# A change to a kernel

A Trainium2 kernel in Tile. Each change is traced through the code before it is run; then its result is given, and at the end why.

## The inputs

From the reference program:

~~~python
kernel_name = 'mk_sandwich_d1_jaxref_r4_06d1b7'
~~~

The reference program's inputs, by name, type and shape:

~~~text
L0_attn_x: float32 [8, 512, 256]
L0_attn_in_proj_w: float32 [1024, 256]
L0_attn_conv_w: float32 [512, 1, 4]
L0_attn_conv_b: float32 [512]
L0_attn_x_proj_w: float32 [33, 512]
L0_attn_dt_proj_w: float32 [512, 1]
L0_attn_dt_proj_b: float32 [512]
L0_attn_A_log: float32 [512, 16]
L0_attn_D: float32 [512]
L0_attn_out_proj_w: float32 [256, 512]
L0_ffn_Wq: float32 [16, 256, 64]
L0_ffn_Wk: float32 [16, 256, 64]
L0_ffn_Wv: float32 [16, 8, 256, 64]
L0_ffn_Wo: float32 [16, 8, 64, 256]
L0_ffn_Wsel_v: float32 [16, 8, 256]
L0_ffn_Wsel_o: float32 [16, 8, 256]
L0_ffn_ln1_g: float32 [256]
L0_ffn_ln1_b: float32 [256]
L0_ffn_ln2_g: float32 [256]
L0_ffn_ln2_b: float32 [256]
L0_ffn_W1: float32 [256, 1024]
L0_ffn_b1: float32 [1024]
L0_ffn_W2: float32 [1024, 256]
L0_ffn_b2: float32 [256]
~~~

## The kernel

This version passes the check below. Parts that the changes do not touch are left out, as marked.

~~~python
import heapq
import math
from contextlib import ExitStack
import concourse.bass as bass
import concourse.tile as tile
from concourse import mybir
from concourse._compat import with_exitstack
from concourse.masks import make_identity
F32 = mybir.dt.float32
AF = mybir.ActivationFunctionType
ALU = mybir.AluOpType
AX = mybir.AxisListType
PSUM = bass.MemoryType.PSUM
P = 128
B, S, D = 8, 512, 256
ND = D // P
NT = S // P
DI, NS, KC = 512, 16, 4
NC = DI // P
NG = 2
H, HP, E, F = 16, 64, 8, 1024
NF = F // P
NROT, BASE = 32, 10000.0
EPS = 1e-5
X0 = 6.5
S0 = 0.99849881774
FAR = 1e30
LEAST = 0.5
NET, FIRST = -9, 0.2
NS_PER_COL = {"tensor_tensor_scan": 2.2, "reciprocal": 6.4, "bn_stats": 1.5}
MANUAL = {mybir.EngineType.PE, mybir.EngineType.DVE, mybir.EngineType.Activation, mybir.EngineType.Pool}
CW, CB, DTB, DD, AL = 0, 4, 5, 6, 7
NCH = AL + NS
class _Norm:
    def __init__(self, nc, vector, const, pool):
        self.nc, self.vector, self.pool = nc, vector, pool
        self.power = const.tile([P, NT], F32, name="minus_half")
        nc.gpsimd.memset(self.power, -0.5)
    def __call__(self, out, rows):
        nc, vector, n = self.nc, self.vector, len(rows)
        st = self.pool.tile([P, n, 6], F32, tag="ln_st", name="ln_st")
        mv = self.pool.tile([P, n, 2], F32, tag="ln_mv", name="ln_mv")
        rs = self.pool.tile([P, n], F32, tag="ln_rs", name="ln_rs")
        for i, r in enumerate(rows):
            vector.bn_stats(st[:, i, :], r)
            vector.bn_aggr(mv[:, i, :], st[:, i, :])
            yield 0.0
        vector.tensor_scalar(rs, mv[:, :, 1], EPS, None, ALU.add)
        nc.gpsimd.tensor_tensor(rs, rs, self.power[:, :n], ALU.pow)
        yield 1.5
        for i, r in enumerate(rows):
            vector.tensor_scalar(
                out[:, i, :], r, mv[:, i, 0:1], rs[:, i : i + 1], ALU.subtract, ALU.mult
            )
            yield 0.1
class _Order:
    def __init__(self):
        self.now, self.n, self.queue, self.rest = 0.0, 0, [], []
        self.here, self.vec = 0.0, 0.0
    def pe(self, us):
        self.now += us
        self.here = self.now
    def vector(self, us):
        self.vec = max(self.vec, self.here) + us
    def after(self, us, do):
        heapq.heappush(self.queue, (self.here + us, self.n, do))
        self.n += 1
    def then(self, us, do):
        heapq.heappush(self.queue, (max(self.here, self.vec) + us, self.n, do))
        self.n += 1
    def start(self, parts, rank, us=0.0):
        self.rest.append([self.here + us, rank, parts])
    def _part(self, r, at):
        self.here, vec = at, self.vec
        wait = next(r[2], None)
        if wait is None:
            self.rest.remove(r)
        else:
            r[0] = max(self.here, self.vec if self.vec > vec else 0.0) + wait
    def run(self, until=None):
        while until is None or not until():
            due = self.queue[0][0] if self.queue else self.now + FAR
            most = min(due, self.now)
            ready = [r for r in self.rest if r[0] <= most]
            if ready and self.vec < most - LEAST + 1e-6:
                r = min(ready, key=lambda r: r[1])
                self._part(r, max(r[0], self.vec))
            elif due <= self.now:
                self.here = due
                heapq.heappop(self.queue)[2]()
            else:
                self.here = self.now
                if until is None:
                    return
                times = [max(r[0], self.vec + LEAST) for r in self.rest] + [due]
                self.now = self.here = min(times)
class _Vector:
    def __init__(self, engine, order):
        self.engine, self.order = engine, order
    def __getattr__(self, name):
        def traced(*args, **kw):
            cols = max(math.prod(a.shape[1:]) for a in args if hasattr(a, "shape"))
            self.order.vector(0.1 + NS_PER_COL.get(name, 1.13) * 1e-3 * cols)
            return getattr(self.engine, name)(*args, **kw)
        return traced
@with_exitstack
def kernel_body(
# ... lines 108 to 126 left out
):
    nc = tc.nc
    const = ctx.enter_context(tc.tile_pool(name="const", bufs=1))
    small = ctx.enter_context(tc.tile_pool(name="small", bufs=3))
    ident = const.tile([P, P], F32, name="ident")
    make_identity(nc, ident)
    order_of = _Order()
    vector = _Vector(nc.vector, order_of)
    norm = _Norm(nc, vector, const, small)
    args = (x, m_in, m_chan, m_x, m_dt, m_out, wqk, wv, wo, wsel, w1, b1, w2, rows, rope, turn)
    _layers(tc, ident, order_of, vector, norm, *args, out)
def _layers(
    tc, ident, order_of, vector, norm, x, m_in, m_chan, m_x, m_dt, m_out, wqk, wv, wo, wsel, w1,
    b1, w2, rows, rope, turn, out,
):
    nc = tc.nc
    with ExitStack() as ctx:
        pool = lambda name, bufs, **kw: ctx.enter_context(tc.tile_pool(name=name, bufs=bufs, **kw))
        const = pool("const1", 1)
        wpool = pool("weights", 2)
        seq = pool("seq", 2)
        big = pool("big", 7)
        half = pool("half", 5)
        work = pool("work", 2)
        one = pool("one", 1)
        step = pool("step", 2)
        small = pool("small1", 4)
        psum = pool("psum", 3, space=PSUM)
        psum_a = pool("psum_a", 1, space=PSUM)
        x1_d = [tc.dram_tile([P, NT, D], F32, name=f"x1_d_{b}") for b in range(B)]
        go_d = [tc.dram_tile([H * E, S], F32, name=f"go_d_{b}") for b in range(B)]
        bc_d = [tc.dram_tile([2 * NS + 1, S], F32, name=f"bc_d_{b}") for b in range(B)]
        sz_d = [tc.dram_tile([NC // 2, P, 2, S], F32, name=f"sz_d_{b}") for b in range(B)]
        wqk_d = [tc.dram_tile([P, 2, ND, P], F32, name=f"wqk_d_{i}") for i in range(H // 2)]
        chan = const.tile([P, NC, NCH], F32, name="chan")
        w_x = const.tile([P, NC, 2 * NS + 1], F32, name="w_x")
        w_dt = const.tile([P, NC], F32, name="w_dt")
        decay = const.tile([P, NC, NS], F32, name="decay")
        w_sel = const.tile([P, ND, 2 * H * E], F32, name="w_sel")
        angle = const.tile([P, 2, 1, S], F32, name="angle")
        sign = const.tile([P, 1], F32, name="sign")
        b1_t = const.tile([P, NF], F32, name="b1_t")
        rows_t = const.tile([P, 4, D], F32, name="rows_t")
        g1, o1, g2, o2 = (rows_t[:, i : i + 1, :].to_broadcast([P, NT, D]) for i in range(4))
        order = const.tile([P, E], F32, name="order")
        for e in range(E):
            nc.gpsimd.memset(order[:, e : e + 1], float(E - e))
        def first_constants():
            nc.sync.dma_start(out=chan, in_=m_chan)
            nc.sync.dma_start(out=w_x, in_=m_x)
            nc.sync.dma_start(out=w_dt, in_=m_dt.rearrange("o (m p) -> p (o m)", p=P))
            nc.scalar.activation(decay, chan[:, :, AL : AL + NS], AF.Exp)
            nc.scalar.mul(decay, decay, -1.0)
        def later_constants():
            nc.sync.dma_start(out=w_sel, in_=wsel)
            nc.sync.dma_start(out=angle[:, :, 0, :], in_=rope)
            half_turn = half.tile([P, P], F32, tag="half", name="half_turn")
            nc.sync.dma_start(out=half_turn, in_=turn)
            nc.sync.dma_start(out=b1_t, in_=b1)
            nc.sync.dma_start(
                out=rows_t.rearrange("p r d -> p (r d)"),
                in_=rows[:, : 4 * D].to_broadcast([P, 4 * D]),
            )
            yield 8.0
            vector.tensor_reduce(sign, half_turn, AX.X, ALU.add)
            vector.tensor_scalar(angle[:, 1, 0, :], angle[:, 1, 0, :], sign, None, ALU.mult)
            for i in range(H // 2):
                w = wpool.tile([P, 2, ND, P], F32, tag="wqk", name=f"wqk_s_{i}")
                nc.sync.dma_start(out=w, in_=wqk[i])
                yield 6.0
                nc.scalar.mul(w[:, 0], w[:, 0], HP**-0.5)
                nc.sync.dma_start(out=wqk_d[i], in_=w)
        def banks(name):
            return psum.tile([P, 2, S], F32, tag="mm", name=name)
        def to_features(to, frm, name):
            ps = banks(f"ps_tr_{name}")
            for c in range(ND):
                for t in range(NT):
                    nc.tensor.transpose(ps[:, c, bass.ts(t, P)], frm[:, t, bass.ts(c, P)], ident)
            nc.scalar.copy(to, ps)
        das = [const.tile([P, NG, S], F32, name=f"da_{i}") for i in range(2)]
        for da in das:
            nc.gpsimd.memset(da[:, :, 0:1], 0.0)
        n = NT * 2 * H
        state = {}
        pe, after, then = order_of.pe, order_of.after, order_of.then
        def front(b):
            while b > 1 and not (b - 2 in gated and (b < 3 or b - 3 in finished)):
                yield 1.0
            xin = big.tile([P, NT, D], F32, tag="big", name=f"xin_{b}")
            nc.sync.dma_start(out=xin, in_=x[b].rearrange("(t p) d -> p t d", p=P))
            xn = big.tile([P, NT, D], F32, tag="big", name=f"xn_m_{b}")
            yield 5.0
            yield from norm(xn, [xin[:, t, :] for t in range(NT)])
            xt = one.tile([P, ND, S], F32, tag="xt_m", name=f"xt_m_{b}")
            to_features(xt, xn, f"m_{b}")
            pe(1.05)
            yield 1.2
            def project(m):
                w = wpool.tile([P, ND, 2 * P], F32, tag="w_m", name=f"w_in_{b}_{m}")
                nc.sync.dma_start(out=w, in_=m_in[:, :, m * P : (m + 2) * P])
                ps = banks(f"ps_in_{b}_{m}")
                for i in range(2):
                    for c in range(ND):
                        nc.tensor.matmul(
                            ps[:, i, :], lhsT=w[:, c, bass.ts(i, P)], rhs=xt[:, c, :],
                            start=(c == 0), stop=(c == ND - 1),
                        )
                pe(3.42)
                return ps
            def gate():
                for m in range(0, NC, 2):
                    ps = project(NC + m)
                    sz = big.tile([P, 2, S], F32, tag="big", name=f"sz_{b}_{m}")
                    nc.scalar.activation(sz, ps, AF.Silu)
                    nc.sync.dma_start(out=sz_d[b][m // 2], in_=sz)
                    yield 1.5
            raw = []
            for m in range(0, NC, 2):
                ps = project(m)
                raw.append(big.tile([P, 2, S], F32, tag="big", name=f"raw_{b}_{m}"))
                nc.scalar.copy(raw[-1], ps)
                yield 1.2
            while b == 1 and 0 not in through:
                yield 1.0
            xs = []
            for m in range(NC):
                if m % 2 == 0:
                    xs.append(big.tile([P, 2, S], F32, tag="big", name=f"xs_{b}_{m}"))
                src, to = raw[m // 2][:, m % 2, :], xs[-1][:, m % 2, :]
                tap = lambda k: chan[:, m, CW + k : CW + k + 1]
                vector.tensor_scalar(
                    to, src, tap(KC - 1), chan[:, m, CB : CB + 1], ALU.mult, ALU.add
                )
                for k in range(KC - 1):
                    yield 0.0
                    late = KC - 1 - k
                    vector.scalar_tensor_tensor(
                        to[:, late:], src[:, : S - late], tap(k), to[:, late:], ALU.mult, ALU.add
                    )
                yield 0.0
            yield 0.1
            for xc in xs:
                nc.scalar.activation(xc, xc, AF.Silu)
            yield 3.6
            px = banks(f"ps_x_{b}")
            for m in range(NC):
                nc.tensor.matmul(
                    px[: 2 * NS + 1, 0, :], lhsT=w_x[:, m, :], rhs=xs[m // 2][:, m % 2, :],
                    start=(m == 0), stop=(m == NC - 1),
                )
            pe(3.42)
            bcd = half.tile([2 * NS + 1, S], F32, tag="half", name=f"bcd_{b}")
            nc.scalar.copy(bcd, px[: 2 * NS + 1, 0, :])
            nc.sync.dma_start(out=bc_d[b], in_=bcd)
            row = half.tile([P, S], F32, tag="half", name=f"row_{b}")
            nc.sync.dma_start(
                out=row, in_=bc_d[b][2 * NS : 2 * NS + 1, :].to_broadcast([P, S])
            )
            yield 1.0
            if b:
                yield from gate()
            yield 2.0
            us, lns = [], []
            for m in range(0, NC, 2):
                u = big.tile([P, 2, S], F32, tag="big", name=f"u_{b}_{m}")
                for i in range(2):
                    nc.scalar.activation(u[:, i, :], row, AF.Abs, **step_size(m + i))
                yield 1.4
                nc.scalar.activation(u, u, AF.Exp, scale=-1.0)
                us.append(u)
                yield 1.1
            for u in us:
                m = 2 * len(lns)
                ln = big.tile([P, 2, S], F32, tag="big", name=f"ln_{b}_{m}")
                lns.append(ln)
                nc.scalar.activation(ln, u, AF.Ln, bias=1.0)
                yield 2.4
                for i in range(2):
                    w = half.tile([P, S], F32, tag="half", name=f"w_{b}_{m + i}")
# ... lines 307 to 311 left out
                yield 0.0
            prepared[b] = xs, lns, row
            if b == 0:
                yield 9.0
                yield from gate()
        def step_size(m):
            return dict(scale=w_dt[:, m : m + 1], bias=chan[:, m, DTB : DTB + 1])
        def mamba(b):
            while b not in prepared or (b and b - 1 not in scanned):
                yield 0.5
            xs, lns, row = prepared[b]
            dt = one.tile([P, NC, S], F32, tag="dt", name=f"dt_{b}")
            dtx = one.tile([P, NC, S], F32, tag="dtx", name=f"dtx_{b}")
            for m in range(NC):
                nc.scalar.activation(dt[:, m, :], row, AF.Relu, **step_size(m))
                if m % 2:
                    yield 1.0
            for m in range(0, NC, 2):
                two = slice(m, m + 2)
                vector.tensor_tensor(dt[:, two], dt[:, two], lns[m // 2], ALU.add)
                yield 0.0
                vector.tensor_tensor(dtx[:, two], dt[:, two], xs[m // 2], ALU.mult)
                yield 0.1
            while b and b - 1 not in through:
                yield 0.5
            xc = one.tile([P, NC, S], F32, tag="xc", name=f"xc_{b}")
            for m in range(NC):
                nc.scalar.mul(xc[:, m, :], xs[m // 2][:, m % 2, :], chan[:, m, DD : DD + 1])
            def decays(k):
                g, m = k // NC * NG, k % NC
                for j in range(NG):
                    nc.scalar.activation(
                        das[k % 2][:, j, 1:S], dt[:, m, 1:S], AF.Exp,
                        scale=decay[:, m, g + j : g + j + 1],
                    )
            def add(k, h, j):
                nc.gpsimd.dma_start(out=xc[:, k % NC, :], in_=h[:, j, :], accum_op=ALU.add)
            scanning.add(b)
            if b + 1 < B:
                order_of.start(front(b + 1), 2 * b - 1 if b else FIRST)
                order_of.start(mamba(b + 1), 2 * (b + 1))
            steps = NS // NG * NC
            decays(0)
            hs = {}
            for k in range(steps):
                g, m = k // NC * NG, k % NC
                if m == 0:
                    bt = step.tile([P, NG, S], F32, tag="bt", name=f"bt_{b}_{g}")
                    ct = step.tile([P, NG, S], F32, tag="ct", name=f"ct_{b}_{g}")
                    for to, r in ((bt, g), (ct, NS + g)):
                        nc.sync.dma_start(
                            out=to.rearrange("p n s -> p (n s)"),
                            in_=bc_d[b][r : r + NG, :].rearrange("n s -> (n s)").unsqueeze(0)
                            .to_broadcast([P, NG * S]),
                        )
                h = hs[k] = step.tile([P, NG, S], F32, tag="h", bufs=4, name=f"h_{b}_{k}")
                vector.tensor_tensor(
                    h, bt, dtx[:, m : m + 1, :].to_broadcast([P, NG, S]), ALU.mult
                )
                if k + 1 < steps:
                    decays(k + 1)
                yield 0.0
                flat = h.rearrange("p n s -> p (n s)")
                vector.tensor_tensor_scan(
                    flat, das[k % 2].rearrange("p n s -> p (n s)"), flat, 0.0, ALU.mult, ALU.add
                )
                if k:
                    add(k - 1, hs[k - 1], 0)
                if k > 1:
                    add(k - 2, hs.pop(k - 2), 1)
                yield 0.0
                vector.tensor_tensor(h, h, ct, ALU.mult)
                yield 0.0
            add(steps - 1, hs[steps - 1], 0)
            add(steps - 2, hs[steps - 2], 1)
            scanned.add(b)
            while 0 < b < B - 1 and b + 1 not in prepared:
                yield 0.5
            sz = []
            for m in range(0, NC, 2):
                sz.append(big.tile([P, 2, S], F32, tag="big", name=f"sz_1_{b}_{m}"))
                nc.sync.dma_start(out=sz[-1], in_=sz_d[b][m // 2])
            xin = big.tile([P, NT, D], F32, tag="big", name=f"xin_1_{b}")
            nc.sync.dma_start(out=xin, in_=x[b].rearrange("(t p) d -> p t d", p=P))
            yield 5.2
            add(steps - 1, hs[steps - 1], 1)
            yield 3.5
            for m in range(0, NC, 2):
                vector.tensor_tensor(xc[:, m : m + 2], xc[:, m : m + 2], sz[m // 2], ALU.mult)
                yield 0.0
            yield 0.1
            w = []
            for m in range(0, NC, 2):
                w.append(wpool.tile([P, 2, D], F32, tag="w_m", name=f"w_out_{b}_{m}"))
                nc.sync.dma_start(out=w[-1], in_=m_out[:, m : m + 2, :])
            po = banks(f"ps_out_{b}").rearrange("p a (t d) -> p (a t) d", d=D)
            for t in range(NT):
                for m in range(NC):
                    nc.tensor.matmul(
                        po[:, t, :], lhsT=xc[:, m, bass.ts(t, P)], rhs=w[m // 2][:, m % 2, :],
                        start=(m == 0), stop=(m == NC - 1),
                    )
                pe(1.71)
                if t == 1:
                    yield 0.0
            through.add(b)
            x1 = big.tile([P, NT, D], F32, tag="big", name=f"x1_{b}")
            nc.scalar.copy(x1, po)
            yield 1.2
            yield from norm(x1, [x1[:, t, :] for t in range(NT)])
            vector.tensor_tensor(x1, x1, xin, ALU.add)
            nc.sync.dma_start(out=x1_d[b], in_=x1)
            yield 0.0
            while b > 1 and b - 2 not in summed:
                yield 1.0
            xn = big.tile([P, NT, D], F32, tag="big", name=f"xn_{b}")
            yield from norm(xn, [x1[:, t, :] for t in range(NT)])
            xt = seq.tile([P, ND, S], F32, tag="xt", name=f"xt_{b}")
            to_features(xt, xn, f"g_{b}")
            pe(1.05)
            yield 1.2
            key = big.tile([P, n, E], F32, tag="big", name=f"key_{b}")
            s = big.tile([P, n, E], F32, tag="big", name=f"s_{b}")
            ps = banks(f"ps_sel_{b}")
            for t in range(NT):
                for c in range(ND):
                    nc.tensor.matmul(
                        ps[:, t // 2, bass.ts(t % 2, 2 * H * E)], lhsT=xt[:, c, bass.ts(t, P)],
                        rhs=w_sel[:, c, :], start=(c == 0), stop=(c == ND - 1),
                    )
            pe(3.42)
            yield 0.1
            flat = ps.rearrange("p a (n e) -> p (a n) e", e=E)
            vector.tensor_scalar(key, flat, X0, None, ALU.min)
            nc.scalar.activation(s, flat, AF.Exp, scale=-1.0)
            yield 2.5
            vector.tensor_scalar(s, s, 1.0, None, ALU.add)
            yield 0.0
            gv = seq.tile([P, NT, H, E], F32, tag="gv", name=f"gv_{b}")
            gt = half.tile([P, NT, H, E], F32, tag="half", name=f"gt_{b}")
            which = "p (t g h) e -> p t g h e"
            def best(g, to):
                mine = lambda tile: tile.rearrange(which, t=NT, g=2)[:, :, g]
                sg, kg = mine(s), mine(key)
                for t in range(NT):
                    vector.reciprocal(sg[:, t], sg[:, t])
                    yield 0.0
                a = half.tile([P, NT, H, E], F32, tag="half", name=f"a_{b}_{g}")
                vector.tensor_scalar(a, sg, S0, 0.0, ALU.subtract, ALU.max)
                yield 0.0
                vector.scalar_tensor_tensor(kg, a, 16.0, kg, ALU.mult, ALU.add)
                yield 0.0
                for k in range(2):
                    hit = half.tile([P, NT, H, E], F32, tag="half", name=f"hit_{b}_{g}_{k}")
                    top = small.tile([P, NT, H], F32, tag="top", bufs=1, name=f"top_{b}_{g}_{k}")
# ... lines 467 to 492 left out
        def heads(b, best, gt):
# ... lines 494 to 501 left out
            go = half.tile([P, S], F32, tag="half", name=f"go_{b}")
# ... lines 503 to 505 left out
        class Pair:
            def __init__(self, b, pair):
                self.b, self.pair, self.id = b, pair, f"{b}_{pair}"
                self.xt, self.gv = state[b]
                self.p, self.og = {}, {}
                self.done = set()
            def need(self, *what):
                order_of.run(lambda: self.done.issuperset(what))
            def project(self):
                w = wpool.tile([P, 2, ND, P], F32, tag="wqk", name=f"wqk_{self.id}")
                nc.sync.dma_start(out=w, in_=wqk_d[self.pair])
                ps = banks(f"ps_qk_{self.id}")
                for i in range(2):
                    for c in range(ND):
                        nc.tensor.matmul(
                            ps[:, i, :], lhsT=w[:, i, c, :], rhs=self.xt[:, c, :],
                            start=(c == 0), stop=(c == ND - 1),
                        )
                pe(3.42)
                after(0.05, lambda: self.turned(ps))
            def turned(self, ps):
                self.sin = work.tile([P, 2, S], F32, tag="ve", name=f"sin_{self.id}")
                vector.tensor_tensor(
                    self.sin, ps, angle[:, 1].to_broadcast([P, 2, S]), ALU.mult
                )
                self.qk = one.tile([P, 2, S], F32, tag="qk", name=f"qk_{self.id}")
                vector.tensor_tensor(
                    self.qk, ps, angle[:, 0].to_broadcast([P, 2, S]), ALU.mult
                )
                then(0.0, self.rotate)
            def rotate(self):
                for j in range(0, P, HP):
                    for to, frm in ((j, j + NROT // 2), (j + NROT // 2, j)):
                        nc.gpsimd.dma_start(
                            out=self.qk[to : to + NROT // 2].rearrange("p i s -> p (i s)"),
                            in_=self.sin[frm : frm + NROT // 2].rearrange("p i s -> p (i s)"),
                            accum_op=ALU.add,
                        )
                self.done.add("qk")
            def scores(self, t):
                self.need("qk")
                if t == 0:
                    self.pt = one.tile([P, 2, NT, S], F32, tag="pt", name=f"pt_{self.id}")
# ... lines 549 to 556 left out
                low = small.tile([P, 2], F32, tag="low", name=f"low_{self.id}_{t}")
                p = self.p[t] = work.tile([P, 2, S], F32, tag="p", name=f"p_{self.id}_{t}")
                total = small.tile([P, 2], F32, tag="total", name=f"total_{self.id}_{t}")
                def lowest():
                    vector.tensor_reduce(low, ps, AX.X, ALU.max, negate=True)
                    then(0.0, exponentials)
                def exponentials():
                    for j in range(2):
                        nc.scalar.activation(
                            p[:, j, :], ps[:, j, :], AF.Exp, bias=low[:, j : j + 1],
                            accum_out=total[:, j : j + 1],
                        )
                    after(2.0, scaled)
                def scaled():
                    vector.reciprocal(total, total)
                    for j in range(2):
                        nc.scalar.mul(p[:, j, :], p[:, j, :], total[:, j : j + 1])
                    self.done.add(("p", t))
# ... lines 575 to 584 left out
                def copied():
                    nc.scalar.copy(
                        self.pt[:, :, :, bass.ts(t, P)], pp.rearrange("p j (i q) -> p j i q", q=P)
                    )
                    self.done.add(("pt", t))
                after(0.05, copied)
            def values(self, k):
                if k == 0:
                    self.v = one.tile([P, 2, NT, HP], F32, tag="v", name=f"v_{self.id}")
                j, t = k // 2, k % 2 * 2
                if t == 0:
                    self.wv = wpool.tile([P, ND, E * HP], F32, tag="wv", name=f"wv_{self.id}_{j}")
# ... lines 597 to 606 left out
            def weighted(self, k, ps):
                j, t = k // 2, k % 2 * 2
                ve = work.tile([P, 2, E, HP], F32, tag="ve", name=f"ve_{self.id}_{k}")
# ... lines 610 to 620 left out
            def attend(self):
# ... lines 622 to 630 left out
                self.o = one.tile([P, 1, S], F32, tag="o", name=f"o_{self.id}")
# ... lines 632 to 634 left out
            def weigh(self, q):
                gb = wpool.tile([P, 2, S], F32, tag="gb", name=f"gb_{self.id}_{q}")
                for j in range(2):
                    r = (2 * self.pair + j) * E + 2 * q
                    nc.sync.dma_start(
                        out=gb[j * HP : j * HP + HP].rearrange("p e s -> p (e s)"),
                        in_=go_d[self.b][r : r + 2, :].rearrange("e s -> (e s)")
                        .unsqueeze(0).to_broadcast([HP, 2 * S]),
                    )
                og = self.og[q] = work.tile([P, 2, S], F32, tag="og", name=f"og_{self.id}_{q}")
                vector.tensor_tensor(og, self.o.to_broadcast([P, 2, S]), gb, ALU.mult)
            def add_output(self, k):
                if self.pair == 0 and k == 0:
                    sums[self.b] = psum_a.tile([P, ND, S], F32, tag="sum", name=f"ps_a_{self.b}")
                pa, q, i = sums[self.b], k // 2, k % 2
                order_of.run(lambda: q in self.og)
                if i == 0:
                    w = self.wo = wpool.tile(
# ... lines 653 to 668 left out
        def feed_forward(b, pa):
            xt, _ = state.pop(b)
            acc = big.tile([P, ND, S], F32, tag="big", name=f"acc_{b}")
# ... lines 672 to 682 left out
            y = big.tile([P, NT, D], F32, tag="big", name=f"y_{b}")
# ... lines 684 to 690 left out
            yt = big.tile([P, ND, S], F32, tag="big", name=f"yt_{b}")
# ... lines 692 to 694 left out
            b2 = half.tile([P, 1, D], F32, tag="half", name=f"b2_{b}")
            nc.sync.dma_start(out=b2[:, 0, :], in_=rows[:, 4 * D :].to_broadcast([P, D]))
            vector.tensor_tensor(y, y, b2.to_broadcast([P, NT, D]), ALU.add)
            for k in range(2):
                w = big.tile([P, ND, F // 2], F32, tag="big", name=f"w1_{b}_{k}")
                nc.sync.dma_start(out=w, in_=w1[:, :, k * F // 2 : (k + 1) * F // 2])
                hid = []
                for f in range(0, NF // 2, 2):
                    ps = banks(f"ps_f1_{b}_{k}_{f}")
                    h = big.tile([P, 2, S], F32, tag="big", name=f"hid_{b}_{k}_{f}")
# ... lines 705 to 719 left out
                w = big.tile([P, NF // 2, D], F32, tag="big", name=f"w2_{b}_{k}")
                nc.sync.dma_start(out=w, in_=w2[:, k * NF // 2 : (k + 1) * NF // 2, :])
                ps = banks(f"ps_f2_{b}_{k}").rearrange("p a (t d) -> p (a t) d", d=D)
                for t in range(NT):
                    for f in range(NF // 2):
# ... lines 725 to 727 left out
                        )
                    pe(1.71)
                    if t == 1:
                        yield 0.0
# ... lines 732 to 734 left out
            z = big.tile([P, NT, D], F32, tag="big", name=f"z_{b}")
            x1 = big.tile([P, NT, D], F32, tag="big", name=f"x1_f_{b}")
            nc.sync.dma_start(out=x1, in_=x1_d[b])
            yield from norm(z, [y[:, t, :] for t in range(NT)])
            vector.tensor_tensor(z, z, g2, ALU.mult)
            yield 0.0
            vector.tensor_tensor(z, z, o2, ALU.add)
# ... lines 742 to 745 left out
            finished.add(b)
        sums, prepared = {}, {}
        scanning, scanned, through, gated, summed, finished = (set() for _ in range(6))
        def follow(b, pair):
            b, pair = (b, pair + 1) if pair + 1 < H // 2 else (b + 1, 0)
            if b < B:
                order_of.run(lambda: b in state)
                pairs[b, pair] = Pair(b, pair)
                pairs[b, pair].project()
        def ahead(n, following):
# ... lines 756 to 758 left out
            ):
                if isinstance(part, int):
                    if last:
                        last.add_output(part)
                elif isinstance(part, str):
                    {"v": n.values, "s": n.scores, "t": n.turn_over}[part[0]](int(part[1]))
                else:
                    part()
                order_of.run()
        last = None
        with tc.manual_schedule(engines=MANUAL):
            first = front(0)
            order_of.start(first, 0, next(first))
            order_of.start(mamba(0), 0)
            first_constants()
            order_of.run(lambda: 0 in scanning)
            order_of.start(later_constants(), NET)
            order_of.run(lambda: 0 in state)
            pairs = {}
            follow(-1, H // 2 - 1)
            for b in range(B):
                for pair in range(H // 2):
                    now = pairs.pop((b, pair))
                    ahead(now, lambda: follow(b, pair))
                    if pair == 0 and b:
                        order_of.start(feed_forward(b - 1, sums[b - 1]), NET)
                    order_of.run(lambda: b in gated)
                    now.attend()
                    order_of.run()
                    last = now
            for k in range(E):
                last.add_output(k)
                order_of.run()
            order_of.start(feed_forward(B - 1, sums[B - 1]), NET)
            order_of.run(lambda: not (order_of.queue or order_of.rest))
def _constants(np):
    half = NROT // 2
    inv = np.float32(BASE) ** (-np.arange(half, dtype=np.float32) / np.float32(half))
    ang = inv[:, None] * np.arange(S, dtype=np.float32)[None, :]
    cos, sin = np.ones((HP, S), np.float32), np.zeros((HP, S), np.float32)
    cos[:NROT] = np.tile(np.cos(ang), (2, 1))
    sin[:NROT] = np.tile(np.sin(ang), (2, 1))
    rope = np.stack([np.tile(cos, (2, 1)), np.tile(sin, (2, 1))], 1)
    turn = np.zeros((P, P), np.float32)
    for h in range(2):
        for i in range(half):
            a, b = h * HP + i, h * HP + half + i
            turn[b, a] = -1.0
            turn[a, b] = 1.0
    return rope, turn
def _laid_out(np, v):
    v = {k: np.asarray(a) for k, a in v.items()}
    m = {k[len("L0_attn_"):]: a for k, a in v.items() if k.startswith("L0_attn_")}
    f = {k[len("L0_ffn_"):]: a for k, a in v.items() if k.startswith("L0_ffn_")}
    def blocks(a):
        return np.moveaxis(a.reshape(-1, P, *a.shape[1:]), 0, 1)
    chan = np.concatenate(
        [m["conv_w"][:, 0, :]] + [m[k][:, None] for k in ("conv_b", "dt_proj_b", "D")] + [m["A_log"]], 1
    )
    x_rows = np.concatenate([m["x_proj_w"][1:], m["x_proj_w"][:1]], 0)
    qk = np.stack([f["Wq"], f["Wk"]], 0).reshape(2, H // 2, 2, ND, P, HP)
    qk = qk.transpose(1, 4, 0, 3, 2, 5).reshape(H // 2, P, 2, ND, P)
    wv = f["Wv"].reshape(H, E, ND, P, HP).transpose(0, 3, 2, 1, 4).reshape(H, P, ND, E * HP)
    wo = f["Wo"].reshape(H, E // 2, P, D).transpose(0, 2, 1, 3)
# ... lines 823 to 842 left out
def kernel(**inputs):
# ... lines 844 to 848 left out
    for name, a in _laid_out(np, inputs).items():
# ... lines 850 to 852 left out
        args.append(nc.dram_tensor(f"in_{name}_dram", a.shape, dt, kind="ExternalInput").ap())
    args.append(nc.dram_tensor("out_dram", (B, S, D), F32, kind="ExternalOutput").ap())
# ... lines 855 to 859 left out
~~~

## The check

Each version is built for the chip and then run in the instruction-level simulator with its race detector on. The run must end, and the outputs must be finite and agree with the reference within bounds. A version can fail by a data race, a semaphore race, a deadlock, NaN or inf, wrong values, a read of memory that it has not written, or a refusal by the build. The simulator fills memory that was never written with NaN and refuses most reads of bytes that still belong to an earlier tile. Tile gives a tile its slot at its first write; tiles of one tag take their slots in the order in which the code first writes them, while other ready work may be reordered; a deadlock over slots is found when the kernel is built.

## Change 1, to the kernel above

~~~diff
--- before.py
+++ after.py
@@ -26,6 +26,7 @@
 S0 = 0.99849881774
 FAR = 1e30
 LEAST = 0.5
+LEAST_FIRST = 0.1
 NET, FIRST = -9, 0.2
 NS_PER_COL = {"tensor_tensor_scan": 2.2, "reciprocal": 6.4, "bn_stats": 1.5}
 MANUAL = {mybir.EngineType.PE, mybir.EngineType.DVE, mybir.EngineType.Activation, mybir.EngineType.Pool}
@@ -53,10 +54,13 @@
                 out[:, i, :], r, mv[:, i, 0:1], rs[:, i : i + 1], ALU.subtract, ALU.mult
             )
             yield 0.1
+class Free(float):
+    pass
 class _Order:
     def __init__(self):
         self.now, self.n, self.queue, self.rest = 0.0, 0, [], []
         self.here, self.vec = 0.0, 0.0
+        self.least = LEAST_FIRST
     def pe(self, us):
         self.now += us
         self.here = self.now
@@ -73,16 +77,22 @@
     def _part(self, r, at):
         self.here, vec = at, self.vec
         wait = next(r[2], None)
+        if r in self.rest:
+            self.rest.remove(r)
         if wait is None:
-            self.rest.remove(r)
+            return
+        r[0] = max(self.here, self.vec if self.vec > vec else 0.0) + wait
+        if isinstance(wait, Free):
+            heapq.heappush(self.queue, (r[0], self.n, lambda: self._part(r, r[0])))
+            self.n += 1
         else:
-            r[0] = max(self.here, self.vec if self.vec > vec else 0.0) + wait
+            self.rest.append(r)
     def run(self, until=None):
         while until is None or not until():
             due = self.queue[0][0] if self.queue else self.now + FAR
             most = min(due, self.now)
             ready = [r for r in self.rest if r[0] <= most]
-            if ready and self.vec < most - LEAST + 1e-6:
+            if ready and self.vec < most - self.least + 1e-6:
                 r = min(ready, key=lambda r: r[1])
                 self._part(r, max(r[0], self.vec))
             elif due <= self.now:
@@ -92,7 +102,7 @@
                 self.here = self.now
                 if until is None:
                     return
-                times = [max(r[0], self.vec + LEAST) for r in self.rest] + [due]
+                times = [max(r[0], self.vec + self.least) for r in self.rest] + [due]
                 self.now = self.here = min(times)
 class _Vector:
     def __init__(self, engine, order):
@@ -162,6 +172,7 @@
         w_x = const.tile([P, NC, 2 * NS + 1], F32, name="w_x")
         w_dt = const.tile([P, NC], F32, name="w_dt")
         decay = const.tile([P, NC, NS], F32, name="decay")
+        b_t = const.tile([P, NT, NS], F32, name="b_t")
         w_sel = const.tile([P, ND, 2 * H * E], F32, name="w_sel")
         angle = const.tile([P, 2, 1, S], F32, name="angle")
         sign = const.tile([P, 1], F32, name="sign")
@@ -213,15 +224,25 @@
         def front(b):
             while b > 1 and not (b - 2 in gated and (b < 3 or b - 3 in finished)):
                 yield 1.0
-            xin = big.tile([P, NT, D], F32, tag="big", name=f"xin_{b}")
+            while b == 2 and 1 not in state:
+                yield 1.0
+            free = Free if b == 1 else float
+            def tile_for(name, tag):
+                of, tag = (work, tag) if b == 1 else (big, "big")
+                return of.tile([P, 2, S], F32, tag=tag, name=name)
+            as_rows = lambda a: a.rearrange("p i s -> p (i s)").rearrange("p (t d) -> p t d", d=D)
+            xin = as_rows(tile_for(f"xin_{b}", "p"))
             nc.sync.dma_start(out=xin, in_=x[b].rearrange("(t p) d -> p t d", p=P))
-            xn = big.tile([P, NT, D], F32, tag="big", name=f"xn_m_{b}")
+            xn = as_rows(tile_for(f"xn_m_{b}", "p"))
             yield 5.0
             yield from norm(xn, [xin[:, t, :] for t in range(NT)])
-            xt = one.tile([P, ND, S], F32, tag="xt_m", name=f"xt_m_{b}")
+            if b == 1:
+                xt = tile_for("xt_m_1", "p")
+            else:
+                xt = one.tile([P, ND, S], F32, tag="xt_m", name=f"xt_m_{b}")
             to_features(xt, xn, f"m_{b}")
             pe(1.05)
-            yield 1.2
+            yield free(1.2)
             def project(m):
                 w = wpool.tile([P, ND, 2 * P], F32, tag="w_m", name=f"w_in_{b}_{m}")
                 nc.sync.dma_start(out=w, in_=m_in[:, :, m * P : (m + 2) * P])
@@ -240,15 +261,13 @@
                     sz = big.tile([P, 2, S], F32, tag="big", name=f"sz_{b}_{m}")
                     nc.scalar.activation(sz, ps, AF.Silu)
                     nc.sync.dma_start(out=sz_d[b][m // 2], in_=sz)
-                    yield 1.5
+                    yield free(1.5)
             raw = []
             for m in range(0, NC, 2):
                 ps = project(m)
-                raw.append(big.tile([P, 2, S], F32, tag="big", name=f"raw_{b}_{m}"))
+                raw.append(tile_for(f"raw_{b}_{m}", "ve"))
                 nc.scalar.copy(raw[-1], ps)
-                yield 1.2
-            while b == 1 and 0 not in through:
-                yield 1.0
+                yield free(1.2) if m == 0 else 1.2
             xs = []
             for m in range(NC):
                 if m % 2 == 0:
@@ -265,10 +284,10 @@
                         to[:, late:], src[:, : S - late], tap(k), to[:, late:], ALU.mult, ALU.add
                     )
                 yield 0.0
-            yield 0.1
+            yield free(0.1)
             for xc in xs:
                 nc.scalar.activation(xc, xc, AF.Silu)
-            yield 3.6
+            yield free(3.6)
             px = banks(f"ps_x_{b}")
             for m in range(NC):
                 nc.tensor.matmul(
@@ -279,23 +298,32 @@
             bcd = half.tile([2 * NS + 1, S], F32, tag="half", name=f"bcd_{b}")
             nc.scalar.copy(bcd, px[: 2 * NS + 1, 0, :])
             nc.sync.dma_start(out=bc_d[b], in_=bcd)
+            if b == 0:
+                pb = banks("ps_b")
+                for t in range(NT):
+                    nc.tensor.transpose(
+                        pb[:, 0, bass.ts(t, NS)], bcd[:NS, bass.ts(t, P)], ident[:NS, :NS]
+                    )
+                nc.scalar.copy(b_t.rearrange("p t n -> p (t n)"), pb[:, 0, : NT * NS])
             row = half.tile([P, S], F32, tag="half", name=f"row_{b}")
             nc.sync.dma_start(
                 out=row, in_=bc_d[b][2 * NS : 2 * NS + 1, :].to_broadcast([P, S])
             )
-            yield 1.0
+            yield free(1.0)
+            while b == 1 and 0 not in scanning:
+                yield Free(1.0)
             if b:
                 yield from gate()
-            yield 2.0
+            yield free(2.0)
             us, lns = [], []
             for m in range(0, NC, 2):
-                u = big.tile([P, 2, S], F32, tag="big", name=f"u_{b}_{m}")
+                u = tile_for(f"u_{b}_{m}", "og")
                 for i in range(2):
                     nc.scalar.activation(u[:, i, :], row, AF.Abs, **step_size(m + i))
-                yield 1.4
+                yield free(1.4)
                 nc.scalar.activation(u, u, AF.Exp, scale=-1.0)
                 us.append(u)
-                yield 1.1
+                yield free(1.1)
             for u in us:
                 m = 2 * len(lns)
                 ln = big.tile([P, 2, S], F32, tag="big", name=f"ln_{b}_{m}")
@@ -320,8 +348,46 @@
             while b not in prepared or (b and b - 1 not in scanned):
                 yield 0.5
             xs, lns, row = prepared[b]
+            steps = NS // NG * NC
             dt = one.tile([P, NC, S], F32, tag="dt", name=f"dt_{b}")
             dtx = one.tile([P, NC, S], F32, tag="dtx", name=f"dtx_{b}")
+            def decays(k):
+                g, m = k // NC * NG, k % NC
+                for j in range(NG):
+                    nc.scalar.activation(
+                        das[k % 2][:, j, 1:S], dt[:, m, 1:S], AF.Exp,
+                        scale=decay[:, m, g + j : g + j + 1],
+                    )
+            if b == 0:
+                turned = one.tile([P, 2, NT, S], F32, tag="pt", name="dtx_t")[:, 0]
+            ins = {}
+            def turn_inputs(m):
+                ps = banks(f"ps_dtx_{m}").rearrange("p i s -> p (i s)")
+                for t in range(NT):
+                    for i in range(2):
+                        nc.tensor.transpose(
+                            ps[:, bass.ts(2 * t + i, P)], dtx[:, m + i, bass.ts(t, P)], ident
+                        )
+                pe(1.05)
+                nc.scalar.copy(
+                    turned[:, :, m * P : (m + 2) * P], ps.rearrange("p (t c) -> p t c", c=2 * P)
+                )
+            def inputs(k):
+                g, m = k // NC * NG, k % NC
+                if m == 0:
+                    diag = step.tile([P, NT, NG, P], F32, tag="bt", name=f"diag_{g}")
+                    ins["diag"] = diag
+                    for t in range(NT):
+                        for j in range(NG):
+                            nc.scalar.mul(diag[:, t, j, :], ident, b_t[:, t, g + j : g + j + 1])
+                ps = ins[k] = banks(f"ps_u_{k}")
+                for t in range(NT):
+                    for j in range(NG):
+                        nc.tensor.matmul(
+                            ps[:, j, bass.ts(t, P)], lhsT=turned[:, t, bass.ts(m, P)],
+                            rhs=ins["diag"][:, t, j, :], start=True, stop=True,
+                        )
+                pe(1.75)
             for m in range(NC):
                 nc.scalar.activation(dt[:, m, :], row, AF.Relu, **step_size(m))
                 if m % 2:
@@ -332,60 +398,84 @@
                 yield 0.0
                 vector.tensor_tensor(dtx[:, two], dt[:, two], xs[m // 2], ALU.mult)
                 yield 0.1
+                if b == 0:
+                    turn_inputs(m)
             while b and b - 1 not in through:
                 yield 0.5
+            decays(0)
+            if b == 0:
+                inputs(0)
             xc = one.tile([P, NC, S], F32, tag="xc", name=f"xc_{b}")
             for m in range(NC):
                 nc.scalar.mul(xc[:, m, :], xs[m // 2][:, m % 2, :], chan[:, m, DD : DD + 1])
-            def decays(k):
-                g, m = k // NC * NG, k % NC
-                for j in range(NG):
-                    nc.scalar.activation(
-                        das[k % 2][:, j, 1:S], dt[:, m, 1:S], AF.Exp,
-                        scale=decay[:, m, g + j : g + j + 1],
-                    )
-            def add(k, h, j):
-                nc.gpsimd.dma_start(out=xc[:, k % NC, :], in_=h[:, j, :], accum_op=ALU.add)
+            def add(k, j):
+                if 0 <= k < by_dma:
+                    nc.gpsimd.dma_start(
+                        out=xc[:, k % NC, :], in_=hs[k][:, j, :], accum_op=ALU.add
+                    )
+            def add_last(k):
+                m, h = k % NC, hs[k]
+                if m % 2 == 0:
+                    last.append(
+                        banks("ps_y") if m else psum_a.tile([P, 2, S], F32, tag="sum", name="ps_y_0")
+                    )
+                terms = [h[:, j, :] for j in range(NG)] + [xc[:, m, :]]
+                for i, a in enumerate(terms):
+                    nc.tensor.matmul(
+                        last[-1][:, m % 2, :], lhsT=ident, rhs=a,
+                        start=(i == 0), stop=(i == len(terms) - 1),
+                    )
+                pe(2.6)
             scanning.add(b)
             if b + 1 < B:
-                order_of.start(front(b + 1), 2 * b - 1 if b else FIRST)
+                if b:
+                    order_of.start(front(b + 1), 2 * b - 1)
                 order_of.start(mamba(b + 1), 2 * (b + 1))
-            steps = NS // NG * NC
-            decays(0)
-            hs = {}
+            hs, last, by_dma = {}, [], steps if b else steps - NC
             for k in range(steps):
                 g, m = k // NC * NG, k % NC
                 if m == 0:
-                    bt = step.tile([P, NG, S], F32, tag="bt", name=f"bt_{b}_{g}")
                     ct = step.tile([P, NG, S], F32, tag="ct", name=f"ct_{b}_{g}")
-                    for to, r in ((bt, g), (ct, NS + g)):
+                    spread = [(ct, NS + g)]
+                    if b:
+                        bt = step.tile([P, NG, S], F32, tag="bt", name=f"bt_{b}_{g}")
+                        spread.insert(0, (bt, g))
+                    for to, r in spread:
                         nc.sync.dma_start(
                             out=to.rearrange("p n s -> p (n s)"),
                             in_=bc_d[b][r : r + NG, :].rearrange("n s -> (n s)").unsqueeze(0)
                             .to_broadcast([P, NG * S]),
                         )
                 h = hs[k] = step.tile([P, NG, S], F32, tag="h", bufs=4, name=f"h_{b}_{k}")
-                vector.tensor_tensor(
-                    h, bt, dtx[:, m : m + 1, :].to_broadcast([P, NG, S]), ALU.mult
-                )
+                u = h
+                if b:
+                    vector.tensor_tensor(
+                        h, bt, dtx[:, m : m + 1, :].to_broadcast([P, NG, S]), ALU.mult
+                    )
+                else:
+                    u = ins.pop(k)
                 if k + 1 < steps:
                     decays(k + 1)
-                yield 0.0
-                flat = h.rearrange("p n s -> p (n s)")
+                if b:
+                    yield 0.0
+                flat = lambda a: a.rearrange("p n s -> p (n s)")
                 vector.tensor_tensor_scan(
-                    flat, das[k % 2].rearrange("p n s -> p (n s)"), flat, 0.0, ALU.mult, ALU.add
+                    flat(h), flat(das[k % 2]), flat(u), 0.0, ALU.mult, ALU.add
                 )
-                if k:
-                    add(k - 1, hs[k - 1], 0)
-                if k > 1:
-                    add(k - 2, hs.pop(k - 2), 1)
+                if b == 0 and k + 1 < steps:
+                    inputs(k + 1)
+                add(k - 1, 0)
+                add(k - 2, 1)
+                hs.pop(k - 2, None)
+                if k - 1 >= by_dma:
+                    add_last(k - 1)
                 yield 0.0
                 vector.tensor_tensor(h, h, ct, ALU.mult)
                 yield 0.0
-            add(steps - 1, hs[steps - 1], 0)
-            add(steps - 2, hs[steps - 2], 1)
+            add(steps - 1, 0)
+            add(steps - 2, 1)
             scanned.add(b)
-            while 0 < b < B - 1 and b + 1 not in prepared:
+            while 1 < b < B - 1 and b + 1 not in prepared:
                 yield 0.5
             sz = []
             for m in range(0, NC, 2):
@@ -393,11 +483,16 @@
                 nc.sync.dma_start(out=sz[-1], in_=sz_d[b][m // 2])
             xin = big.tile([P, NT, D], F32, tag="big", name=f"xin_1_{b}")
             nc.sync.dma_start(out=xin, in_=x[b].rearrange("(t p) d -> p t d", p=P))
-            yield 5.2
-            add(steps - 1, hs[steps - 1], 1)
-            yield 3.5
+            if b:
+                yield 5.2
+                add(steps - 1, 1)
+                yield 3.5
+            else:
+                add_last(steps - 1)
+                yield 0.1
             for m in range(0, NC, 2):
-                vector.tensor_tensor(xc[:, m : m + 2], xc[:, m : m + 2], sz[m // 2], ALU.mult)
+                y = last[m // 2] if last else xc[:, m : m + 2]
+                vector.tensor_tensor(xc[:, m : m + 2], y, sz[m // 2], ALU.mult)
                 yield 0.0
             yield 0.1
             w = []
@@ -415,6 +510,8 @@
                 if t == 1:
                     yield 0.0
             through.add(b)
+            if b == 2:
+                order_of.least = LEAST
             x1 = big.tile([P, NT, D], F32, tag="big", name=f"x1_{b}")
             nc.scalar.copy(x1, po)
             yield 1.2
@@ -770,6 +867,7 @@
             first = front(0)
             order_of.start(first, 0, next(first))
             order_of.start(mamba(0), 0)
+            order_of.start(front(1), FIRST, 6.0)
             first_constants()
             order_of.run(lambda: 0 in scanning)
             order_of.start(later_constants(), NET)
~~~

### Trace

1. Hunks in order.
- `LEAST_FIRST`, class `Free`, `self.least`: host-side scheduling only.
- `_part`/`run`: a `Free` wait puts the generator on the queue instead of `rest`.
- `b_t`: new const, [128,4,16] F32, 256 B per partition.
- `front`: batch 1 takes `xin`, `xn`, `xt` from work tag "p", `raw` from "ve" and `u` from "og". Front(2) waits for `1 in state`. The batch-1 wait for `0 in through` goes; a wait for `0 in scanning` precedes `gate`.
- `ps_b`: PE transposes of B rows, copied to `b_t`.
- `mamba`: `decays` moves up. Batch 0 gets `turned` (tag "pt"), `diag` (tag "bt") and `ps_u_k` (tag "mm").
- `add_last`: `ps_y_0` (psum_a "sum") and `ps_y` ("mm"). The scan reads `u`.
- Tail: PSUM `y` for batch 0. The prepared-wait is now `1 < b`. `least` is restored at b == 2. Front(1) starts at 6.0.

2. Can the `Free` route lose or double a generator? `_part` removes `r` if present, then either pushes `(r[0], self.n, lambda)` with a later `self.n += 1`, or appends to `rest`. Heap ties are broken by the unique `n`. A popped lambda calls `_part(r, r[0])`, where `r` is absent from `rest`, so removal is skipped. A finished generator returns. The poll `while b == 1 and 0 not in scanning: yield Free(1.0)` moves its due time by 1.0 each trip, so `self.now = min(times)` advances and front(0) and mamba(0) reach their turns. Closed by `r[0] = ... + wait`.

3. Small tags for front(1). "p" has 2 slots: xin_1 and xn_m_1 take both. xt_m_1 is a third tile, first written by `nc.scalar.copy(to, ps)`, which depends through the transposes on the norm's last `tensor_scalar`, the last reader of xin_1. It closes. "ve": raw_1_0 and raw_1_2, read only by the taps. "og": u_1_0 and u_1_2, last needed in the Ln loop. All are 4096 B, as the pair tiles are. Pairs begin only after `0 in state`, after 32 scans of mamba(0), while front(1) needs only `0 in scanning`. The views `"p i s -> p (i s)"` then `"p (t d)"` give 4 x 256 = 1024 elements.

4. Tag "big", 7 slots, early. Raw_0 (2) + xs_0 (2) + xs_1 (2) = 6; the raws leave after the taps. Then xs_0 2 + xs_1 2 + u_0 2 + ln_0_0 1 = 7; ln_0_2 waits for u_0_0, whose use in its loop trip is earlier in the text (the `w` lines are partly left out). Gate(0): xs_0 2, xs_1 2, ln_0 2, sz_0_0 1 = 7; sz_0_2 waits on a store of sz_0_0 by the sync queue, which needs no later instruction. Once scanning holds 0, both xs_0 and ln_0 have had their last readers issued. Tail of mamba(0): xs_1 2, ln_1 2, sz 2, xin 1 = 7; x1_0 comes after the sz multiplies. No cycle.

5. Does B reach `b_t` correctly? `x_rows` puts rows 1.. first, so rows 0..15 of bcd are B. Each transpose takes [16,128] with `ident[:NS, :NS]` and writes [128,16] at columns 16t; four make 64 columns, equal to `NT * NS`. The writer of `b_t` precedes `prepared[0]`, hence the first `diag`.

6. `turn_inputs(0)`: t=0..3, i=0..1, blocks 2t+i = 0..7, 1024 columns, each block inside one bank. The copy views them as (t, 256) into `turned[:, :, 0:256]`; m=2 fills 256:512. Every byte that `inputs` reads is written: `turned[:, t, ts(m,P)]` over m=0..3. The other half of the "pt" tile is never read.

7. `inputs(k)`: diag[t,j] = ident scaled per time partition by B[g+j]. The product of turned.T with it gives dtx[c,s]*B[s], the old `h` before the scan. Trips: k=0 gives g=0,m=0; k=17 gives g=8,m=1; k=31 gives g=14,m=3, and g+j=15 is in range. Each block has `start=True`. The Trainium skill's PSUM page says that clears bits for the bank and not data, and no block accumulates, so earlier blocks survive. Diag is 4*2*128 = 1024 floats, the size of bt.

8. Scan operands: `flat(das[k % 2])` in SBUF, `flat(u)` in PSUM, output `h` in SBUF. VectorE may take at most one tensor input from PSUM by the same PSUM page, which holds here. Column 0 of each da half remains 0, so state restarts at j=1. `decays(k+1)` writes the other da buffer; `decays(0)` moved earlier still follows dt's writes.

9. PSUM slots: 3 "mm" of two banks plus one psum_a of two make 8 banks. At trip k, `ps_u_k` is live; `inputs(k + 1)` is issued after scan k. Projections of front(1) rotate through the others, each drained by an activation issued beside it. No "mm" holder waits on a later PE instruction.

10. Sums for batch 0: by_dma = 28. Trip 28: add(27,0), add(26,1). Trip 29: add(28,0) is skipped, add(27,1) is issued, add_last(28). Trips 30 and 31: add_last(29), add_last(30); after the loop add_last(31). Every k is covered with both j. `add_last(28)` appends ps_y_0 (m=0) and add_last(30) appends ps_y (m=2). Each uses start on its first of three terms, and m=1, m=3 use the other bank, so groups never interleave in one bank. xc[:, m] is read after the accumulating DMAs, in traced order. `hs.pop(k - 2, None)` leaves 30 and 31 for the end. For b>0 by_dma = 32 keeps the old sequence, with add(31,1) in the tail.

11. psum_a: ps_y_0 is read by the sz multiply before `through.add(0)`; `ps_a_0` arrives later from pair 0. "pt": turned's last read is inputs(31), before pair 0's `pt`. "h" with 4 slots: h_4 needs add(0,1), issued in trip 2.

12. Waits between generators: mamba(1) tail no longer waits for `2 in prepared`, while front(2) waits for `1 in state`; left together they would lock, but `1 < b` removes the loop. Mamba(2) waits for prepared[3]; front(3) waits for 1 in gated and 0 in finished, as earlier.

13. Does front(2) now share "big" with feed_forward(0)? Formerly prepared[2] preceded state 1 and so that feed. Now front(2) starts after state 1, while feed_forward(0) starts only after `ahead` for pair (1,0). If both ran, xs_2 2 + ln_2 2 + y, yt, hid would pass 7, and an activation might wait for a slot that a later activation frees. The smaller `least` gives mamba(1) more turns, so state 1 should come well inside batch 0's eight pairs, with front(2) following there. What decides it lies in left-out lines, so this stays a risk and not a finding.

14. Shared "half", 5 slots: row_0, row_1, bcd and w's; row_1 is held until mamba(1)'s Relu, with gt, a and hit from batch 0 beside it. The visible count is 4, within 5; the rest of `best` is left out. Norm tags have 3 slots, and the early norms are two at most.

15. Weighing: arithmetic, operands, PSUM groups and the add bookkeeping all close. The forecast is a pass. The riskiest new access is the scan of `ps_u_k`, closed by `ins[k] = banks(...)`, filled fully before `ins.pop(k)`. What remains is a slot deadlock from front(2) meeting feed_forward(0).

Verdict before the run: it passes the check (chance of passing: 69 in 100).

### Result

The version passed the check.

## Why change 1 passed

A near version deadlocked:

~~~text
DeadlockException: Deadlock detected!
Tile wqk_s_2_517 (needed by I-518, InstDMACopy from kernel.py::198) is waiting for a slot of tag 'wqk' of pool 'weights' (bufs=2); all of that tag's slots are held by wqk_s_0_465, wqk_s_1_487.
Tile wv_0_1_0_1449 (needed by I-1450, InstDMACopy from kernel.py::678) is waiting for a slot of tag 'wv' of pool 'weights' (bufs=2); all of that tag's slots are held by wv_0_0_0_1229, wv_0_0_1_1310.
Tile xt_m_1_242 (needed by I-252, InstTensorCopy from kernel.py::209) is waiting for a slot of tag 'xt_m' of pool 'one' (bufs=1); all of that tag's slots are held by xt_m_0_196.
[cut]
~~~

From that version to this one (the hunks that bear on the fault; 11 others are left out):

~~~diff
--- before.py
+++ after.py
@@ -226,8 +237,11 @@
             yield 5.0
             yield from norm(xn, [xin[:, t, :] for t in range(NT)])
-            xt = one.tile([P, ND, S], F32, tag="xt_m", name=f"xt_m_{b}")
+            if b == 1:
+                xt = tile_for("xt_m_1", "p")
+            else:
+                xt = one.tile([P, ND, S], F32, tag="xt_m", name=f"xt_m_{b}")
             to_features(xt, xn, f"m_{b}")
             pe(1.05)
-            yield 1.2
+            yield free(1.2)
             def project(m):
                 w = wpool.tile([P, ND, 2 * P], F32, tag="w_m", name=f"w_in_{b}_{m}")
~~~

The easiest place to break was the feature tile of the early batch. `order_of.start(front(1), FIRST, 6.0)` traces front(1) before batch 0's gate, which for b == 0 comes only after `prepared[b] = xs, lns, row` and `yield 9.0`. Gate(0) still reads `xt_m_0` through `project(NC + m)`.

The near version put `xt_m_1` in the one-slot tag "xt_m". Its message says so: `xt_m_1_242`, needed by I-252, waits for the slot held by `xt_m_0_196`. I-252 is likely the `nc.scalar.copy(to, ps)` of `to_features`. The slot frees only after gate(0)'s matmuls. In the order kept by `tc.manual_schedule(engines=MANUAL)`, those likely stand behind front(1)'s matmuls on PE, which read `xt_m_1`. The wqk and wv waits are likely downstream: the `nc.scalar.mul` that uses `wqk_s_0` stands behind the blocked copy.

Here `xt = tile_for("xt_m_1", "p")` takes a slot of work's two-slot tag instead. It can reuse that of `xin_1`, whose last reader is the norm's final `tensor_scalar`, upstream of the transposes. Batch 2 returns to "xt_m" only after `1 in state`, long past gate(0). The rule is that a slot is released only after all its tile's accessors, the last of them here a reader; the message shows which tile held it. The share of the other edited hunks is not run separately.

On a chip. No chip run of this version is shown, and a pass in the simulator leaves that open.

The trace in hindsight. The forecast was right. Step 3 decided it, by closing the slot of `xt_m_1` in tag "p" through the last reader of `xin_1`. It missed why the tile had moved: nothing in the trace sets gate(0)'s late read of `xt_m_0` against front(1)'s early start, and step 15 ranked the scan of `ps_u_k` as riskiest instead. The last sentence of step 9 is too wide: `ps_y` takes its "mm" slot at add_last(30), and the `sz` multiply that frees it also needs the matmuls of add_last(31), which are issued on PE after further yields. That is harmless in itself, since add_last(31) writes the other bank of the same tile and takes no new slot. Recounted and sound: 7 "big" slots in step 4, 8 banks in step 9, the add bookkeeping for trips 28 to 31 in step 10, and the endless wait avoided by `1 < b` in step 12. Step 13 rested on left-out lines and step 14 on the left-out part of `best`; the pass settles both for this build, as it does the left-out `w` lines in step 4."}

To carry over. When one batch's front is started before an earlier batch has issued its last reads under a manual engine order, check every single-slot tag both use: the earlier tile's last reader must not stand, on its engine, behind work that waits for the later tile's first write.
